# A change to a kernel

A Trainium2 kernel in Tile. Each change is traced through the code before it is run; then its result is given, and at the end why.

## The inputs

From the reference program:

~~~python
kernel_name = 'mk_gnn_preln_d1_gnn_r8_e49cb8'
_drawn_inputs = setup_inputs
def setup_inputs(seed: int=0):
    np.random.seed(seed)
    _w = jnp.asarray
    def _rec_inputs():
        import jax
        import jax.numpy as jnp
        _gk = jax.random.key(seed)
        x = -0.0003713 + 1 * jax.random.normal(jax.random.fold_in(_gk, 1), (6250, 256), jnp.float32)
        src = jax.random.randint(jax.random.fold_in(_gk, 2), (100000,), 0, 6250, jnp.int32)
        dst = jax.random.randint(jax.random.fold_in(_gk, 3), (100000,), 0, 6250, jnp.int32)
        _o = jnp.argsort(dst, stable=True)
        src = src[_o]
        dst = dst[_o]
        return (x, src, dst)
    x, src, dst = _rec_inputs()
    def _L0_gnn_setup():
        import jax, jax.numpy as jnp
        import numpy as np
        N = 6250
        E = 100000
        C = 256
        NOUT = 64
        NL = 4
        def _glorot(key, shape):
            fan_in, fan_out = (shape[-2], shape[-1])
            lim = np.sqrt(6.0 / (fan_in + fan_out)).astype(np.float32)
            return jax.random.uniform(key, shape, jnp.float32, -lim, lim)
        key = jax.random.key(seed)
        ks = jax.random.split(key, 16)
        inp = {'x': jax.random.normal(ks[0], (N, C), jnp.float32), 'src': jax.random.randint(ks[1], (E,), 0, N, jnp.int32), 'dst': jax.random.randint(ks[2], (E,), 0, N, jnp.int32), 'W1s': _glorot(ks[3], (NL - 1, C, C)), 'b1s': jax.random.normal(ks[4], (NL - 1, C), jnp.float32) * 0.01, 'W2s': _glorot(ks[5], (NL - 1, C, C)), 'b2s': jax.random.normal(ks[6], (NL - 1, C), jnp.float32) * 0.01, 'W3s': _glorot(ks[7], (NL - 1, C, C)), 'b3s': jax.random.normal(ks[8], (NL - 1, C), jnp.float32) * 0.01, 'cW1': _glorot(ks[9], (C, C)), 'cb1': jax.random.normal(ks[10], (C,), jnp.float32) * 0.01, 'cW2': _glorot(ks[11], (C, NOUT)), 'cb2': jax.random.normal(ks[12], (NOUT,), jnp.float32) * 0.01, 'cW3': _glorot(ks[13], (NOUT, C)), 'cb3': jax.random.normal(ks[14], (C,), jnp.float32) * 0.01}
        return inp
    _L0_gnn_all = _L0_gnn_setup()
    _L0_gnn_in = {k: v for k, v in _L0_gnn_all.items() if k in ('W1s', 'b1s', 'W2s', 'b2s', 'W3s', 'b3s', 'cW1', 'cb1', 'cW2', 'cb2', 'cW3', 'cb3')}
    del _L0_gnn_all
    return {'x': x, 'src': src, 'dst': dst, 'L0_gnn_W1s': _L0_gnn_in['W1s'], 'L0_gnn_b1s': _L0_gnn_in['b1s'], 'L0_gnn_W2s': _L0_gnn_in['W2s'], 'L0_gnn_b2s': _L0_gnn_in['b2s'], 'L0_gnn_W3s': _L0_gnn_in['W3s'], 'L0_gnn_b3s': _L0_gnn_in['b3s'], 'L0_gnn_cW1': _L0_gnn_in['cW1'], 'L0_gnn_cb1': _L0_gnn_in['cb1'], 'L0_gnn_cW2': _L0_gnn_in['cW2'], 'L0_gnn_cb2': _L0_gnn_in['cb2'], 'L0_gnn_cW3': _L0_gnn_in['cW3'], 'L0_gnn_cb3': _L0_gnn_in['cb3']}
def setup_inputs(seed=0):
    import zlib
    import numpy as np
    out = dict(_drawn_inputs(seed))
    spreads = {}
    factors = {'x': 36.531,
     'L0_gnn_b1s': 64.0,
     'L0_gnn_b2s': 39.015,
     'L0_gnn_b3s': 29.823,
     'L0_gnn_cb1': 200.0,
     'L0_gnn_cb2': 200.0,
     'L0_gnn_cb3': 200.0}
    for name, (base, spread) in spreads.items():
        noise = np.random.default_rng([zlib.crc32(name.encode()), seed]).standard_normal(out[name].shape)
        drawn = base * np.exp(spread * noise) if base else spread * noise
        out[name] = jnp.asarray(drawn.astype(out[name].dtype))
    for name, factor in factors.items():
        out[name] = (out[name] * factor).astype(out[name].dtype)
    return out
~~~

## The kernel

This version passes the check below. Parts that the changes do not touch are left out, as marked.

~~~python
from contextlib import ExitStack
import concourse.bass as bass
import concourse.tile as tile
from concourse import mybir
from concourse.masks import make_identity
from concourse._compat import with_exitstack
F32 = mybir.dt.float32
I32 = mybir.dt.int32
U8 = mybir.dt.uint8
F32R = mybir.dt.float32r
BF16 = mybir.dt.bfloat16
AF = mybir.ActivationFunctionType
OP = mybir.AluOpType
PSUM = bass.MemoryType.PSUM
DRAM = bass.MemoryType.DRAM
P = 128
@with_exitstack
def any_edges(
    ctx: ExitStack,
# ... lines 20 to 33 left out
    cW3: bass.AP,
    cb3: bass.AP,
    out: bass.AP,
):
    nc = tc.nc
    N, C = x.shape
    (E,) = src.shape
    NLAYER = W1s.shape[0]
    NOUT = cW2.shape[1]
    EPS = 1e-5
    KC = C // P
    NT = -(-N // P)
    LAST = N - (NT - 1) * P
# ... lines 47 to 51 left out
    AHEAD = 8
    GN = 4
    groups = [(t, min(GN, NT - t)) for t in range(0, NT, GN)]
    const = ctx.enter_context(tc.tile_pool(name="const", bufs=1))
    dram = ctx.enter_context(tc.tile_pool(name="dram", bufs=1, space=DRAM))
# ... lines 57 to 69 left out
    slots = dram.tile([P * NSLOT, 1], I32, name="slots")
    tables = [dram.tile([N + 1, C], F32, name=f"table{l}") for l in range(NLAYER + 1)]
    for tb in tables:
        nc.scalar.dma_start(out=tb[N:N + 1, :], in_=zrow)
    def rows_io(ap, t0, n, sb, load):
        whole = n if t0 + n < NT or LAST == P else n - 1
        if whole:
            d = ap[t0 * P:(t0 + whole) * P, :].rearrange("(t p) c -> p t c", p=P)
            s = sb[:, :whole, :]
            nc.sync.dma_start(out=s if load else d, in_=d if load else s)
        if whole < n:
            d = ap[(t0 + whole) * P:N, :]
            s = sb[:LAST, whole, :]
            nc.sync.dma_start(out=s if load else d, in_=d if load else s)
    def load_x(pool, t0, n):
        xt = pool.tile([P, GN, C], F32, name="xt", bufs=3)
        if t0 + n == NT and LAST < P:
            nc.vector.memset(xt[:, n - 1, :], 0.0)
        rows_io(x, t0, n, xt, True)
        return xt
    acc3 = acc.rearrange("p (t c) -> p t c", c=C)
    def norm_relu(pool):
        for t0, n in groups:
            xt = load_x(pool, t0, n)
            for i in range(n):
                stats = pool.tile([P, nc.vector.BN_STATS_DIM], F32, name="stats")
                nc.vector.bn_stats(stats, xt[:, i, :])
# ... lines 97 to 103 left out
                nc.vector.tensor_scalar(h, xt[:, i, :], mv[:, 0:1], rstd[:, 0:1],
                                        op0=OP.subtract, op1=OP.mult)
                nc.scalar.activation(acc3[:, t0 + i, :], h, AF.Relu)
            rows_io(tables[0], t0, n, acc3[:, t0:t0 + n, :], False)
    with tc.tile_pool(name="prep", bufs=1) as prep, tc.tile_pool(
        name="norm", bufs=2
    ) as norm, tc.tile_pool(
        name="prep_ps", bufs=2, space=PSUM
    ) as pps, tc.tile_pool(name="prep_ps1", bufs=1, space=PSUM) as pps1:
        fill = prep.tile([P, NSLOT], I32, name="fill")
        nc.vector.memset(fill, N * P)
# ... lines 115 to 121 left out
        nc.vector.memset(src_i, N)
# ... lines 123 to 146 left out
        before = prep.tile([P, P], F32, name="before")
        nc.vector.tensor_scalar(before, before_i, 0.0, None, op0=OP.is_gt)
# ... lines 149 to 153 left out
        for b in range(NB):
            nc.vector.tensor_scalar(eq[:, b, :], hi, float(b), None, op0=OP.is_equal,
                                    op1=OP.add, accum_out=cnt[:, b:b + 1])
# ... lines 157 to 159 left out
        nc.vector.tensor_scalar(tiles_i, tot, float(P - 1), None, op0=OP.add)
        nc.vector.tensor_scalar(tiles_i, tiles_i, 7, None, op0=OP.arith_shift_right)
        tiles = prep.tile([P, NB], F32, name="tiles")
        nc.vector.tensor_copy(tiles, tiles_i)
        ends = prep.tile([P, NB], F32, name="ends")
        nc.vector.tensor_tensor_scan(ends, ones_row[:, :NB], tiles, 0.0, op0=OP.mult, op1=OP.add)
        base = prep.tile([P, NB], F32, name="base")
        nc.vector.tensor_sub(base, ends, tiles)
        nc.vector.tensor_scalar(base, base, float(P), -1.0, op0=OP.mult, op1=OP.add)
        prior = pps1.tile([P, NB], F32, name="prior")
        nc.tensor.matmul(prior, before, cnt, start=True, stop=True)
# ... lines 171 to 174 left out
        nc.vector.tensor_scalar(tt_i[:NB], tot_t[:NB], float(P - 1), None, op0=OP.add)
# ... lines 176 to 184 left out
        for s in range(0, NSLOT, 512):
            w = min(512, NSLOT - s)
            row = pps1.tile([1, 512], F32, name="row")
            nc.tensor.matmul(row[:, :w], ones[:NT, :1], begun[:NT, s:s + w], start=True, stop=True)
            nc.vector.tensor_scalar(off[:, s:s + w], row[:, :w], -1.0, float(C),
                                    op0=OP.add, op1=OP.mult)
        rank = prep.tile([P, EC], F32, name="rank")
        nc.vector.memset(rank, 0.0)
        for b in range(NB):
            run = pps.tile([P, EC], F32, name="run")
            nc.vector.tensor_tensor_scan(run, ones_row, eq[:, b, :], base[:, b:b + 1],
                                         op0=OP.mult, op1=OP.add)
            nc.vector.copy_predicated(rank, eq[:, b, :], run)
        slot = prep.tile([P, EC], I32, name="slot")
# ... lines 199 to 201 left out
        nc.vector.tensor_scalar(slot, slot, 7, None, op0=OP.arith_shift_right)
        addr = prep.tile([P, EC], I32, name="addr")
        nc.vector.scalar_tensor_tensor(addr, lane, float(NSLOT), slot, op0=OP.mult, op1=OP.add)
        scatters = []
        for c in range(EC):
            st = nc.gpsimd.indirect_dma_start(
                out=slots[:, :],
                out_offset=bass.IndirectOffsetOnAxis(ap=addr[:, c:c + 1], axis=0),
# ... lines 210 to 212 left out
            tc.declare_no_dep(st.ins, group="scatter", reason="each edge has a slot of its own")
            tc.add_to_no_dep_group("scatter", st.ins)
            scatters.append(st.ins)
        norm_relu(norm)
        held = prep.tile([P, NSLOT], I32, name="held")
# ... lines 218 to 224 left out
        nc.vector.tensor_scalar(idx, held, 7, None, op0=OP.arith_shift_right)
# ... lines 226 to 228 left out
    wpool = ctx.enter_context(tc.tile_pool(name="weights", bufs=1))
# ... lines 230 to 247 left out
    for l in range(NLAYER):
        layers.append((
# ... lines 250 to 253 left out
    cw3 = wpool.tile([NOUT, C], F32, name="cw3")
    nc.scalar.dma_start(out=cw3, in_=cW3)
    head = (load_w("cw1", cW1), load_b("cb1", cb1), load_w("cw2", cW2), load_b("cb2", cb2),
            cw3, load_bcast("cb3", cb3))
    work = ctx.enter_context(tc.tile_pool(name="work", bufs=2))
    gath = ctx.enter_context(tc.tile_pool(name="gath", bufs=24))
    hots = ctx.enter_context(tc.tile_pool(name="hots", bufs=AHEAD + 4))
    ps_e = ctx.enter_context(tc.tile_pool(name="ps_e", bufs=3, space=PSUM))
    ps_m = ctx.enter_context(tc.tile_pool(name="ps_m", bufs=5, space=PSUM))
    def aggregate(table):
        rows, hot, at = {}, {}, {}
        def ready(j):
            rows[j] = gath.tile([P, C], F32, name="rows")
            nc.gpsimd.indirect_dma_start(
                out=rows[j], out_offset=None, in_=table[:, :],
                in_offset=bass.IndirectOffsetOnAxis(ap=idx[:, j:j + 1], axis=0),
            )
            hot[j] = hots.tile([P, P], F32, name="hot")
            nc.vector.tensor_scalar(hot[j], iota_lo, lo[:, j:j + 1], None, op0=OP.is_equal)
        with tc.manual_schedule(engines={mybir.EngineType.DVE}):
            for j in range(AHEAD):
                ready(j)
            for j in range(NTILE):
# ... lines 277 to 281 left out
                if j + AHEAD < NTILE:
                    ready(j + AHEAD)
                sums = ps_e.tile([P, C], F32, name="sums")
                nc.tensor.matmul(sums, hot.pop(j), rows.pop(j), start=True, stop=True)
                dest = acc[:, bass.ds(at[j % GR], C)]
                nc.vector.tensor_tensor(dest, dest, sums, OP.add)
    def dense(hin, k, w, b, m, width, name):
        mc = -(-m // P)
        mp = min(m, P)
        ht = work.tile([P, KC, GN * P], F32, name=name)
# ... lines 292 to 298 left out
    def mlp(weights, mid, table):
        w1, b1, w2, b2, w3, b3 = weights
        for t0, n in groups:
            width = n * P
            ht = work.tile([P, KC, GN * P], F32, name="ht")
# ... lines 304 to 311 left out
            if table is None:
                xt = load_x(work, t0, n)
                nc.gpsimd.tensor_tensor(xt[:, :n, :], xt[:, :n, :],
                                        b3[:, None, :].to_broadcast([P, n, C]), OP.add)
                o = work.tile([P, GN, C], F32, name="o")
            for i in range(0, n, 2):
                m = min(2, n - i)
                ps = ps_m.tile([P, 2, C], F32, name="ps")
                for q in range(m):
                    cols = slice((i + q) * P, (i + q + 1) * P)
                    if table is None:
                        nc.tensor.matmul(ps[:, q, :], h2[:mid, 0, cols], w3, start=True, stop=True)
                    else:
                        for c in range(KC):
                            nc.tensor.matmul(ps[:, q, :], h2[:, c, cols], w3[:, c, :],
                                             start=(c == 0), stop=(c == KC - 1))
                if table is None:
                    nc.vector.tensor_tensor(o[:, i:i + m, :], ps[:, :m, :], xt[:, i:i + m, :], OP.add)
                else:
                    nc.vector.tensor_tensor(acc3[:, t0 + i:t0 + i + m, :], ps[:, :m, :],
                                            b3[:, None, :].to_broadcast([P, m, C]), OP.add)
            if table is None:
                rows_io(out, t0, n, o, False)
            else:
                rows_io(table, t0, n, acc3[:, t0:t0 + n, :], False)
    for l in range(NLAYER):
        aggregate(tables[l])
        mlp(layers[l], C, tables[l + 1])
    aggregate(tables[NLAYER])
    mlp(head, NOUT, None)
@with_exitstack
def sorted_edges(
    ctx: ExitStack,
# ... lines 345 to 359 left out
    cW3: bass.AP,
    cb3: bass.AP,
    out: bass.AP,
):
    nc = tc.nc
    N, C = x.shape
    (E,) = src.shape
    NLAYER = W1s.shape[0]
    NOUT = cW2.shape[1]
    EPS = 1e-5
    KC = C // P
    NT = -(-N // P)
    LAST = N - (NT - 1) * P
# ... lines 373 to 376 left out
    W = 512
    AHEAD = 3
    BATCH = 4
    Q = P // 4
    TS = 9
    T = 2 * TS
    CUT = (3, 5)
    ROUNDS = [(3, 3), (4, 4), (0, 5), (1, 6), (2, 7), (None, 8)]
# ... lines 385 to 392 left out
    assert gone[-2] == panels[-1] and sorted(
        b + i for b, n in gone[:-2] + gone[-1:] + panels for i in range(n)) == list(range(NT))
    NQ = len(gone)
    PW = 4 * T
    left = [T * sum(n for _, n in gone[:q]) for q in range(NQ + 1)]
    const = ctx.enter_context(tc.tile_pool(name="const", bufs=1))
    dram = ctx.enter_context(tc.tile_pool(name="dram", bufs=1, space=DRAM))
    ps_g = ctx.enter_context(tc.tile_pool(name="ps_g", bufs=1, space=PSUM))
    ps_m = ctx.enter_context(tc.tile_pool(name="ps_m", bufs=2, space=PSUM))
    XY = const.tile([P, NT, 2 * C], F32R, name="XY")
    ident = const.tile([P, P], F32, name="ident")
    clT = const.tile([P, 2, GSUB, NSUB - S0], BF16, name="clT")
    cT, loT = clT[:, 0], clT[:, 1]
    idx = const.tile([P, left[NQ]], I32, name="idx")
    rel = const.tile([P, left[NQ]], F32, name="rel")
    colf = const.tile([P, P], F32, name="colf")
    cols = const.tile([P, HW], BF16, name="cols")
# ... lines 410 to 415 stand in the diff
        whole = n if t0 + n < NT or LAST == P else n - 1
        if whole:
            d = ap[t0 * P:(t0 + whole) * P, :].rearrange("(t p) c -> p t c", p=P)
            s = sb[:, :whole, :]
            nc.sync.dma_start(out=s if load else d, in_=d if load else s)
        if whole < n:
            for r0, r1 in ((0, LAST // 16 * 16), (LAST // 16 * 16, LAST)):
                d = ap[(t0 + whole) * P + r0:(t0 + whole) * P + r1, :]
                s = sb[r0:r1, whole, :]
                nc.sync.dma_start(out=s if load else d, in_=d if load else s)
    def load_w(name, ap, pool, queue, **kw):
        k = ap.shape[0] // P
        w = pool.tile([P, k, ap.shape[1]], F32, name=name, **kw)
        queue.dma_start(out=w, in_=ap.rearrange("(k p) n -> p k n", p=P))
        return w
    def load_biases(pool):
        R = 3 * NLAYER + 2
        rows = pool.tile([R, C], F32, name="brows", bufs=1)
        nc.gpsimd.memset(rows, 0.0)
        r = 0
        for ap in (b1s, cb1, b2s, b3s, cb2):
            n, c = ap.shape if len(ap.shape) == 2 else (1, ap.shape[0])
            nc.scalar.dma_start(out=rows[r:r + n, :c], in_=ap if len(ap.shape) == 2
# ... lines 439 to 441 left out
        def turn():
            ps = ps_m.tile([P, W], F32, name="ps")
            for k in range(KC):
                nc.tensor.transpose(ps[:, k * R:(k + 1) * R], rows[:, k * P:(k + 1) * P],
                                    ident[:R, :R])
            nc.scalar.copy(bias, ps[:, :KC * R].rearrange("p (k r) -> p k r", k=KC))
        n = NLAYER + 1
        return turn, ([bias[:, :, l] for l in range(n)],
                      [bias[:, :, n + l] for l in range(NLAYER)] + [bias[:, :, R - 1]],
                      [bias[:, :, n + NLAYER + l] for l in range(NLAYER)])
    def fused(pool, w3_aps, w1_aps):
        loaded = []
        def load(l):
            if l < NLAYER:
                loaded.append((load_w("w3", w3_aps[l], pool, nc.scalar, bufs=2),
# ... lines 457 to 459 left out
        yield
        for l in range(NLAYER):
            w3, w1 = loaded[l]
            w3t = pool.tile([P, KC, C], F32, name="w3t", bufs=1)
            for k in range(KC):
                ps = ps_m.tile([P, W], F32, name="ps")
                for i in range(KC):
                    nc.tensor.transpose(ps[:, i * P:(i + 1) * P], w3[:, i, k * P:(k + 1) * P],
                                        ident)
                nc.scalar.copy(w3t[:, k, :], ps[:, :C])
            b3b = pool.tile([P, KC, P], F32, name="b3b", bufs=1)
            nc.gpsimd.tensor_copy(b3b, b3[l][:, :, None].to_broadcast([P, KC, P]))
            yield
            w = pool.tile([P, KC + 1, C], F32, name="w31", bufs=1)
            for i in range(KC + 1):
                ps = ps_m.tile([P, W], F32, name="ps")
                for k in range(KC):
                    left = w3t[:, k, i * P:(i + 1) * P] if i < KC else b3b[:, k, :]
                    nc.tensor.matmul(ps[:, :C], left, w1[:, k, :], start=(k == 0),
                                     stop=(k == KC - 1))
                nc.scalar.copy(w[:, i, :], ps[:, :C])
            nc.sync.dma_start(out=w31d[l], in_=w.rearrange("p k c -> p (k c)"))
            load(l + 2)
            yield
    split_e = dram.tile([E + P, 2], F32, name="split_e")
    def look(pool):
# ... lines 486 to 502 left out
        yield
# ... lines 504 to 511 left out
        nc.gpsimd.tensor_scalar(edge, edge, 0.5, None, op0=OP.add)
# ... lines 513 to 516 left out
        for h in range(2):
# ... lines 518 to 521 left out
            nc.vector.tensor_scalar(junk[:NSUB, e0:e1], ps[:NSUB, :e1 - e0], low[:NSUB, 0:1], None,
                                    op0=OP.is_lt, op1=OP.add, accum_out=half[:NSUB, h:h + 1])
        at = pool.tile([P, 1], F32, name="at_f", bufs=1)
        nc.vector.tensor_tensor(at[:NSUB], half[:NSUB, 0:1], half[:NSUB, 1:2], OP.add)
        nc.vector.tensor_scalar(at[:NSUB], at[:NSUB], -1.0, float(P), op0=OP.add, op1=OP.mult)
# ... lines 527 to 537 left out
        nc.vector.scalar_tensor_tensor(two[:U, :, 0], low4[:U], 1.0, hi4[:U],
                                       op0=OP.add, op1=OP.add)
        nc.scalar.copy(two[:U, :, 1], lane[:U])
# ... lines 541 to 546 left out
        nc.gpsimd.indirect_dma_start(
            out=near_i[:NSUB, :], out_offset=None, in_=dst.rearrange("(o e) -> o e", o=1),
# ... lines 549 to 554 left out
        yield
# ... lines 556 to 561 left out
        yield
        near = pool.tile([P, NEAR], F32, name="near", bufs=1)
        nc.vector.tensor_scalar(near[:NSUB], near_i[:NSUB], low[:NSUB, 0:1], None, op0=OP.subtract)
# ... lines 565 to 569 left out
        def windows(q0, q1):
            nc.vector.tensor_scalar(starts[:, q0:q1], less[:NSUB, q0:q1], at[:NSUB, 0:1], 2.0,
                                    op0=OP.add, op1=OP.mult)
            for q in range(q0, q1):
                nc.gpsimd.indirect_dma_start(
                    out=wds[:NSUB, q, :, :].rearrange("p e t -> p (e t)"), out_offset=None,
# ... lines 576 to 579 left out
        for q0, q1, a0, a1 in ((0, 4, 11, 13), (4, 8, 13, 15), (8, 11, 15, 17)):
# ... lines 581 to 583 left out
            for q in range(q0, q1):
                nc.vector.tensor_scalar(junk[:NSUB], near[:NSUB], float(GD * q), None,
                                        op0=OP.is_lt, op1=OP.add, accum_out=less[:NSUB, q:q + 1])
            if q1 < DV:
                windows(q0, q1)
                yield
        nc.vector.tensor_scalar(less[:NSUB, DV:], less[:NSUB, DV:], -0.5, float(NEAR // 2),
                                op0=OP.mult, op1=OP.add)
        windows(8, GSUB)
        first = pool.tile([P, GSUB + 1], F32, name="first", bufs=1)
        nc.vector.tensor_scalar(first[:NSUB], less[:NSUB], at[:NSUB, 0:1], None, op0=OP.add)
        size = pool.tile([P, GSUB], F32, name="size", bufs=1)
        nc.vector.tensor_tensor(size[:NSUB], less[:NSUB, 1:], less[:NSUB, :GSUB], OP.subtract)
        yield
        both = pool.tile([P, 2], F32, name="both", bufs=1)
        sel = pool.tile([P, NQ, PW], F32, name="near_i", bufs=1)
        some = pool.tile([P, NQ, PW], F32, name="rel", bufs=1)
# ... lines 601 to 612 left out
        nc.vector.scalar_tensor_tensor(part[:PW], spread[:PW, :, 1], float(-T), spread[:PW, :, 0],
                                       op0=OP.mult, op1=OP.add)
        for q, (b, _) in enumerate(gone):
            nc.vector.tensor_scalar(part[:PW, q:q + 1], part[:PW, q:q + 1], place[:PW, 0:1],
                                    float(T * P * b), op0=OP.add, op1=OP.add)
# ... lines 618 to 621 left out
        nc.vector.tensor_tensor(skip[:PW], part[:PW], skip[:PW], OP.subtract)
        base = pool.tile([P, NQ], F32, name="base", bufs=1)
        nc.vector.tensor_scalar(base[:PW], spread[:PW, :, 1], -1.0, None, op0=OP.add)
        gds = pool.tile([P, 2, NQ, P], I32, name="near_i", bufs=1)
        gd, gs = gds[:, 0], gds[:, 1]
        for q, (_, n) in enumerate(gone):
            for w, e in ((gd, dst), (gs, src)):
                nc.gpsimd.indirect_dma_start(
                    out=w[:n * T, q, :], out_offset=None, in_=e.rearrange("(o e) -> o e", o=1),
                    in_offset=bass.IndirectOffsetOnAxis(ap=from_i[:n * T, q:q + 1], axis=1),
                )
        yield
        H = GSUB // 4
        for q0 in range(0, GSUB, H):
# ... lines 636 to 640 left out
            for t, o in ((r, cT), (wds[:, q0:q0 + H, :, 1], loT)):
# ... lines 642 to 645 left out
                nc.scalar.copy(o[:, q0:q0 + H, :],
                               ps[:, :H * NSUB].rearrange("p (q s) -> p q s", q=H)[:, :, S0:])
            yield
        fd = pool.tile([P, NQ, P], F32, name="wds", bufs=1)
        fs = pool.tile([P, NQ, P], F32, name="near", bufs=1)
        for q, (_, n) in enumerate(gone):
            nc.vector.tensor_scalar(fd[:n * T, q, :], gd[:n * T, q, :], base[:n * T, q:q + 1], None,
                                    op0=OP.subtract)
            nc.vector.scalar_tensor_tensor(fd[:n * T, q, :], colf[:n * T], skip[:n * T, q:q + 1],
                                           fd[:n * T, q, :], op0=OP.is_ge, op1=OP.mult)
            nc.scalar.copy(fs[:n * T, q, :], gs[:n * T, q, :])
        for t, o in ((fd, rel), (fs, idx)):
            ps = ps_m.tile([P, W], F32, name="ps")
            for q, (_, n) in enumerate(gone):
                nc.tensor.transpose(ps[:, left[q]:left[q + 1]], t[:n * T, q, :],
                                    ident[:n * T, :n * T])
            if o is rel:
                nc.vector.tensor_scalar(o, ps[:, :left[NQ]], -1.0, None, op0=OP.add)
            else:
                nc.vector.tensor_copy(o, ps[:, :left[NQ]])
        yield
# ... lines 667 to 673 left out
        nc.vector.tensor_scalar(size[:NSUB, 0:1], less[:NSUB, GSUB:], less[:NSUB, 0:1],
                                float(TS * P), op0=OP.subtract, op1=OP.is_gt)
        nc.vector.tensor_scalar(size[:NSUB, 1:2], less[:NSUB, Q // GD:Q // GD + 1],
                                less[:NSUB, 0:1], float(CUT[1] * P), op0=OP.subtract, op1=OP.is_gt)
        nc.vector.tensor_scalar(size[:NSUB, 2:3], less[:NSUB, Q // GD:Q // GD + 1],
                                less[:NSUB, 0:1], float(CUT[0] * P), op0=OP.subtract, op1=OP.is_lt)
# ... lines 680 to 684 left out
        nc.vector.tensor_reduce(total, bad[:1, :4], axis=mybir.AxisListType.X, op=OP.add)
        nc.vector.tensor_scalar(good, total, 0.0, None, op0=OP.is_equal)
        yield
    def normed(pool, ps_t, ps_z):
# ... lines 689 to 695 left out
        def load(t0):
# ... lines 697 to 700 left out
            rows_io(x, t0, n, xs[t0], True)
# ... lines 702 to 721 left out
        def turn(s):
            n = pairs[s][1]
            hs = h.pop(s)
# ... lines 725 to 730 left out
            nc.scalar.copy(ht[s][:, :, :n * P],
                           pt.rearrange("p (c n) -> p c n", c=KC)[:, :, :n * P])
        def times(s):
            n = pairs[s][1]
            t = ht.pop(s)
# ... lines 736 to 740 left out
        def high(s):
            i0, n = pairs[s]
            v = zp[s][:, :n * C].rearrange("p (i c) -> p i c", c=C)
            nc.scalar.copy(XY[:, i0:i0 + n, :C], v)
            zs[s] = pool.tile([P, 2, C], F32, name="zs", bufs=3)
            nc.scalar.copy(zs[s][:, :n, :], v)
        def low(s):
            i0, n = pairs[s]
            nc.vector.tensor_tensor(XY[:, i0:i0 + n, C:],
                                    zp.pop(s)[:, :n * C].rearrange("p (i c) -> p i c", c=C),
                                    XY[:, i0:i0 + n, :C].bitcast(F32), OP.subtract)
        def keep(s):
            i0, n = pairs[s]
            rows_io(tables[0], i0, n, zs.pop(s), False)
        for t0 in range(0, 4 * G, G):
            load(t0)
        yield
        for s in range(G):
            moments(s)
        yield
        for s in range(len(pairs) + 5):
            for lag, f in ((3, high), (0, scale), (1, turn), (2, times), (-G, moments), (3, low),
                           (5, keep)):
                if 0 <= s - lag < len(pairs) and (f is not moments or s - lag >= G):
# ... lines 765 to 767 left out
            yield
    with tc.manual_schedule():
        with tc.tile_pool(name="prep", bufs=2) as prep, tc.tile_pool(
            name="ps_t", bufs=2, space=PSUM
        ) as ps_t, tc.tile_pool(name="ps_z", bufs=2, space=PSUM) as ps_z:
            looked = look(prep)
            next(looked)
            rows = normed(prep, ps_t, ps_z)
            next(rows)
# ... lines 777 to 779 left out
            ahead_w = fused(prep, [W3s[l] for l in range(NLAYER)],
                            [W1s[l + 1] for l in range(NLAYER - 1)] + [cW1])
            next(ahead_w)
            next(looked)
# ... lines 784 to 786 left out
            next(looked)
            next(rows)
            turn_biases()
            for _ in ahead_w:
                pass
            for i, _ in enumerate(rows):
                if i < 3 or i % 2 == 0:
                    next(looked, None)
            for _ in looked:
                pass
        work = ctx.enter_context(tc.tile_pool(name="work", bufs=1))
        mat = {}
        weights = {}
        def load_weights(l):
            w2 = load_w("w2", W2s[l] if l < NLAYER else cW2, work, nc.sync)
            if l < NLAYER:
# ... lines 803 to 811 stand in the diff
            weights[l] = w2, w3
        batches = [(p, s, q0) for p, (b0, n) in enumerate(panels)
                   for s in range(2 * b0, 2 * (b0 + n)) for q0 in range(0, GSUB, BATCH)]
        hot = {}
        pairs = {}
        def pair(hots, k):
            if k < len(batches):
                s = batches[k][1]
                pairs[s] = hots.tile([P, 2, GSUB, 2], BF16, name="pairs", bufs=3)
                nc.scalar.copy(pairs[s], clT[:, :, :, s - S0, None].to_broadcast([P, 2, GSUB, 2]))
        def one_hot(o, values, which, n):
            shape = [P, BATCH, n // 2, 2]
            nc.vector.tensor_tensor(
                o.rearrange("p q (n t) -> p q n t", t=2),
                values.rearrange("p (n t) -> p n t", t=2)[:, None, :, :].to_broadcast(shape),
                which[:, :, None, :].to_broadcast(shape), OP.is_equal)
        def low_hot(hots, k):
            if k < len(batches):
                p, s, q0 = batches[k]
                lo = hots.tile([P, BATCH, P], BF16, name="lo", bufs=2)
                one_hot(lo, lanes, pairs[s][:, 1, q0:q0 + BATCH, :], P)
                hot[k] = [lo]
        def high_hot(hots, k):
            if k < len(batches):
                p, s, q0 = batches[k]
                hi = hots.tile([P, BATCH, HW], BF16, name="hi", bufs=2)
                one_hot(hi, cols, pairs[s][:, 0, q0:q0 + BATCH, :], HW)
                hot[k].append(hi)
        def build(hots, ats, ps_b):
            each = GSUB // BATCH
            pair(hots, 0)
            low_hot(hots, 0)
            high_hot(hots, 0)
            step = 0
            for k, (p, s, q0) in enumerate(batches):
                i, half = divmod(s - 2 * panels[p][0], 2)
                if half == 0 and q0 == 0:
                    at = ats.tile([P, NT, P], U8, name="at", bufs=2)
                lo, hi = hot.pop(k)
                if q0 == 0:
                    pair(hots, k + each)
                for q in range(0, BATCH, 2):
                    if q == 0:
                        low_hot(hots, k + 1)
                    elif q == 2:
                        high_hot(hots, k + 1)
# ... lines 858 to 865 left out
                    if step % 4:
                        nc.scalar.copy(o, v)
                    else:
                        nc.vector.tensor_copy(o, v)
                    if half and q0 + q + 2 == GSUB:
                        own = at[:, panels[p][0] + i, :]
                        nc.vector.tensor_tensor(own, own, ident, OP.add)
                        nc.sync.dma_start(out=mats[p][:, i, :], in_=at.rearrange("p h d -> p (h d)"))
                    yield
        CH = 7
        def fetch(l, p):
            n = panels[p][1]
            c = len(mat.setdefault((l, p), [])) * P
            at = chunks.tile([P, 4, CH * P], U8, name="at", bufs=4)
            nc.sync.dma_start(out=at[:, :n, :], in_=mats[p][:, :, c:c + CH * P])
            mat[l, p].extend(at[:, :n, j * P:(j + 1) * P] for j in range(CH))
        due, now, free = [], [0], [0]
        def later(n, fn):
            due.append((now[0] + n, fn))
        def tick():
            now[0] += 1
            run = [f for t, f in due if t <= now[0]]
# ... lines 888 to 899 stand in the diff
                bring()
        def bring():
            while wanted and lent[0] < BACK:
                l, j = wanted.pop(0)
                lent[0] += 1
                z = work.tile([P, 1, C], F32, name="back", bufs=BACK)
                if j == NT - 1 and LAST < P:
                    nc.vector.memset(z, 0.0)
                rows_io(tables[l + 1], j, 1, z, True)
                def back(j=j, z=z):
                    split(j, 1, z)
                    later(1, given)
                later(5, back)
        def given():
            lent[0] -= 1
            bring()
        def mlp(l, b0, n, h1, hurry):
            w = n * P
            end = l == NLAYER
            mid = NOUT if end else C
            mp = min(mid, P)
            start = max(now[0] + 2 - hurry, free[0])
            free[0] = start + (5 + (n + 1) // 2 if hurry else 8)
            h2 = []
            def second(i):
                if i == 0:
                    h2.append(work.tile([P, KC, W], F32, name="h2"))
                ps = ps_m.tile([P, W], F32, name="ps")
                for c in range(KC):
                    nc.tensor.matmul(ps[:mp, :w], weights[l][0][:, c, i * P:i * P + mp],
                                     h1[:, c, :w], start=(c == 0), stop=(c == KC - 1))
                later(2, lambda: nc.scalar.activation(h2[0][:mp, i, :w], ps[:mp, :w], AF.Relu,
                                                      bias=b2[l][:mp, i:i + 1]))
            def third(i):
# ... lines 934 to 940 stand in the diff
                    nc.vector.tensor_tensor(xt[:, :m, :], xt[:, :m, :],
                                            w3[1][:, None, :].to_broadcast([P, m, C]), OP.add)
                ps = ps_m.tile([P, W], F32, name="ps")
                for q in range(m):
                    nodes = slice((i + q) * P, (i + q + 1) * P)
                    o = ps[:, q * C:(q + 1) * C]
                    if end:
                        nc.tensor.matmul(o, h2[0][:mp, 0, nodes], w3[0], start=True, stop=True)
                    else:
                        for c in range(KC):
                            nc.tensor.matmul(o, h2[0][:, c, nodes], w3[:, c, :],
# ... lines 952 to 967 stand in the diff
                    else:
                        for j in blocks:
                            reload(l, j)
                    if sum(1 for k, _ in kept if k == l) == NT:
                        layers[l + 1].begin(now[0])
                        later(1, lambda: load_weights(l + 1))
                later(3 - hurry, store)
            def at(t, fn):
                due.append((t, fn))
            for i in range(-(-mid // P)):
                at(start + i, lambda i=i: second(i))
            for i in range(0, n, 2):
                at(start + 5 - hurry + i // 2, lambda i=i: third(i))
        class Gathered:
            def __init__(self, l):
# ... lines 983 to 985 left out
                self.blocks = [(b, n, i, left[q] + i * T)
                               for q, (b, n) in enumerate(gone) for i in range(n)
                               if l == 0 or (b, n) != panels[-1]]
                self.own = {}
                self.visits = [(g, rounds) for g in range(len(self.blocks)) for rounds in VISITS[l > 0]]
                self.n = len(self.visits)
                self.rows = {}
                self.upto = [0]
                for _, rounds in self.visits:
                    self.upto.append(self.upto[-1] + 2 * len(self.tiles(rounds)))
            @staticmethod
            def tiles(rounds):
                return sorted({k for r in rounds for k in ROUNDS[r] if k is not None})
            def begin(self, t):
                self.first = when[t] + LEAD
                self.pace = (when[self.end] - self.first) / (self.upto[-1] - self.upto[1])
            def send(self, upto):
                while self.sent < min(upto, self.n):
                    g, rounds = self.visits[self.sent]
                    if rounds[0] == 0:
                        b, _, i, _ = self.blocks[g]
                        z = work.tile([P, 1, C], F32, name="own", bufs=3)
                        if b + i == NT - 1 and LAST < P:
                            nc.vector.memset(z, 0.0)
                        rows_io(tables[self.l], b + i, 1, z, True)
# ... lines 1011 to 1021 stand in the diff
            def advance(self):
                if self.first is None:
                    return
                self.send(self.done + ahead[self.l > 0])
                while self.done < self.n and when[min(now[0], len(units))] >= self.first + (
                        self.upto[self.done + 1] - self.upto[1]) * self.pace:
                    self.add()
                    self.send(self.done + ahead[self.l > 0])
            def one_hots(self, v):
                g, rounds = self.visits[v]
# ... lines 1032 to 1038 stand in the diff
                            nc.vector.tensor_tensor(
                                hot[:, i, :, :],
                                colf[:, None, i * Q:(i + 1) * Q].to_broadcast([P, 2, Q]),
                                rel[:, o + k:o + k + TS + 1:TS, None].to_broadcast([P, 2, Q]),
                                OP.is_equal)
            def add(self):
                v = self.done
                g, rounds = self.visits[v]
                b, n, i, _ = self.blocks[g]
                if rounds[0] == 0:
                    self.sums = ps_g.tile([P, W], F32, name="sums")
                if v == 0:
                    self.one_hots(0)
                end = rounds[-1] == len(ROUNDS) - 1
# ... lines 1053 to 1063 stand in the diff
                if end:
# ... lines 1065 to 1071 stand in the diff
                def turn():
                    if g % 2 == 0:
                        self.pt = ps_g.tile([P, KC, 2 * P], F32, name="pt")
                    i = g % 2
                    for c in range(KC):
                        nc.tensor.transpose(self.pt[:, c, i * P:(i + 1) * P],
                                            u[:, c * P:(c + 1) * P], ident)
                    if i == 1 or g == n - 1:
                        for c in range(KC):
                            nc.scalar.activation(h1[:, c, (g - i) * P:(g + 1) * P],
                                                 self.pt[:, c, :(i + 1) * P], AF.Relu,
                                                 bias=b1[self.l][:, c:c + 1])
                    if g == n - 1:
                        mlp(self.l, b, n, h1, b == gone[-1][0])
                later(2 if b == gone[-1][0] else 3, turn)
        EARLY = 8
        PRE = (GSUB * panels[0][1] + EARLY) // 2
        last = [len(panels) - 1 - (l == 0) for l in range(NLAYER + 1)]
        units = [(0, -1, j) for j in range(PRE)] + [
            (l, p, j) for l in range(NLAYER + 1) for p in range(last[l] + 1) for j in range(NT)]
        ahead = [2, 3]
        LEAD, TAIL = 75, 8
        ends = [PRE + NT * sum(k + 1 for k in last[:l + 1]) for l in range(NLAYER + 1)]
        when = [0.0]
        for l, p, _ in units:
            beside = panels[p + 1][1] / 3 if l == 0 and p >= 0 else 0
            when.append(when[-1] + (panels[p][1] + 2 + beside if p >= 0 else 7))
        VISITS = [[[0, 1, 2], [3, 4, 5]], [[0, 1, 2], [3, 4, 5]]]
        layers = [Gathered(l) for l in range(NLAYER + 1)]
        ready, ring = [PRE], {}
        def prepare(u):
            while ready[0] < min(u, len(units)):
                l, p, j = units[ready[0]]
                if l and late is None:
                    return
                if j % CH == 0:
                    while len(mat.get((l, p), ())) < min(NT, j + 3 * CH):
# ... lines 1109 to 1112 left out
                a = rings.tile([P, W], F32R, name="a")
                o = a[:, :n * P].rearrange("p (i d) -> p i d", i=n)
                if l == 0 or j % 2 == 0:
                    nc.scalar.copy(o, mat[l, p][j])
# ... lines 1117 to 1120 left out
        def product(l, p, ps_a, beside):
            b0, n = panels[p]
            w = n * P
            agg = [ps_a.tile([P, W], F32, name="agg") for _ in range(KC)]
            for j in range(NT):
# ... lines 1126 to 1128 left out
                prepare(u + 1 + AHEAD)
                if beside is not None:
                    goal = goals[u - PRE]
                    while built[0] < goal:
                        next(beside)
                        built[0] += 1
                a = ring.pop(u)
# ... lines 1136 to 1141 left out
                if p == last[l]:
                    used.add((l, j))
                    reload(l, j)
            h1 = work.tile([P, KC, W], F32, name="h1", bufs=2)
            hurry = p == last[l]
            for c in range(KC):
                if hurry and c:
                    nc.vector.tensor_scalar(h1[:, c, :w], agg[c][:, :w], b1[l][:, c:c + 1], 0.0,
                                            op0=OP.add, op1=OP.max)
                else:
                    nc.scalar.activation(h1[:, c, :w], agg[c][:, :w], AF.Relu,
                                         bias=b1[l][:, c:c + 1])
            mlp(l, b0, n, h1, hurry)
        load_weights(0)
        total = GSUB * sum(n for _, n in panels)
        built, goals = [0], []
        for l, p, j in units[PRE:PRE + NT * (last[0] + 1)]:
            need = GSUB * sum(n for _, n in panels[:p + 1])
            front = (GSUB * panels[p + 1][1]) * min(j + 1, NT - 2 * CH - 3) // (NT - 2 * CH - 3)
            even = GSUB * panels[0][1] + EARLY + (
                total - GSUB * panels[0][1] - EARLY) * (p * NT + j + 1) // ((last[0] + 1) * NT - 2)
            goals.append(min(total, max(need + front, even)))
        late = None
        chunks = ctx.enter_context(tc.tile_pool(name="chunks", bufs=1))
# ... lines 1166 to 1172 stand in the diff
            layers[0].begin(0)
            layers[0].send(ahead[0])
            beside = build(hots, ats, ps_b)
            while now[0] < PRE:
                for _ in range(2):
                    next(beside)
                    built[0] += 1
                tick()
                layers[0].advance()
                if built[0] == GSUB * panels[0][1]:
                    for _ in range(3):
                        fetch(0, 0)
            for p in range(last[0] + 1):
# ... lines 1186 to 1193 stand in the diff
                product(l, p, ps_a, None)
        while due:
            tick()
            layers[NLAYER].advance()
@with_exitstack
def kernel_body(
    ctx: ExitStack,
    tc: tile.TileContext,
    x: bass.AP,
    src: bass.AP,
    dst: bass.AP,
    W1s: bass.AP,
    b1s: bass.AP,
    W2s: bass.AP,
# ... lines 1208 to 1214 left out
    cW3: bass.AP,
    cb3: bass.AP,
    out: bass.AP,
):
    nc = tc.nc
    keep = ctx.enter_context(tc.tile_pool(name="keep", bufs=1))
    good = keep.tile([1, 1], I32, name="good")
    rest = (x, src, dst, W1s, b1s, W2s, b2s, W3s, b3s, cW1, cb1, cW2, cb2, cW3, cb3, out)
# ... lines 1223 to 1230 left out
def kernel(**inputs):
# ... lines 1232 to 1236 left out
    for name in _INS:
        a = _np.ascontiguousarray(inputs[name])
        arrays[f"in_{name}_dram"] = a
        args.append(nc.dram_tensor(f"in_{name}_dram", a.shape, mybir.dt.from_np(a.dtype), kind="ExternalInput").ap())
    shape, dtype = _OUT
    args.append(nc.dram_tensor("out_0_dram", shape, mybir.dt.from_np(_np.dtype(dtype)), kind="ExternalOutput").ap())
# ... lines 1243 to 1246 left out
~~~

## The check

Each version is built for the chip and then run in the instruction-level simulator with its race detector on. The run must end, and the outputs must be finite and agree with the reference within bounds. A version can fail by a data race, a semaphore race, a deadlock, NaN or inf, wrong values, a read of memory that it has not written, or a refusal by the build. The simulator fills memory that was never written with NaN and refuses most reads of bytes that still belong to an earlier tile. Tile gives a tile its slot at its first write; tiles of one tag take their slots in the order in which the code first writes them, while other ready work may be reordered; a deadlock over slots is found when the kernel is built. The race detector takes semaphore waits and drains, with what follows from them, as order. Queue order serves between TensorE's matmuls and transposes, except in the row-tile case below; on another engine it does not order a compute instruction's write after an earlier compute instruction's read, whatever the distance. It also counts as data races, when nothing orders them, two engines on one PSUM bank and 32-partition quadrant, reads included; two matmuls from different row tiles of one tiling mode into one bank and quadrant; and two Pool instructions in which different Q7 cores both read or both write the same 16 partitions, the cores being counted from each operand's start partition. A wait on an engine's compute instruction covers its earlier compute instructions. Most reads of SBUF or PSUM bytes last written under another tensor's name are refused, padding included.

## Change 1, to the kernel above

~~~diff
--- before.py
+++ after.py
@@ -410,6 +410,7 @@
     lanes = const.tile([P, P], BF16, name="lanes")
     eps = const.tile([P, 1], F32, name="eps")
     tables = [dram.tile([N, C], F32, name=f"table{l}") for l in range(NLAYER + 1)]
+    thirds = [dram.tile([N, 3 * C], BF16, name=f"thirds{l}") for l in range(1, NLAYER + 1)]
     w31d = [dram.tile([P, (KC + 1) * C], F32, name=f"w31_{l}") for l in range(NLAYER)]
     mats = [dram.tile([P, n, NT * P], U8, name=f"mat{p}") for p, (_, n) in enumerate(panels)]
     def rows_io(ap, t0, n, sb, load):
@@ -803,9 +804,9 @@
                 w3 = work.tile([P, KC + 1, C], F32, name="w3")
                 nc.sync.dma_start(out=w3.rearrange("p k c -> p (k c)"), in_=w31d[l])
             else:
-                w3 = late.tile([NOUT, C], F32, name="cw3", bufs=1)
-                nc.sync.dma_start(out=w3, in_=cW3)
-                row = late.tile([P, C], F32, name="cb3r", bufs=1)
+                w3 = work.tile([P, KC + 1, C], F32, name="w3")
+                nc.sync.dma_start(out=w3[:NOUT, 0, :], in_=cW3)
+                w3, row = w3[:NOUT, 0, :], w3[:, 1, :]
                 nc.sync.dma_start(out=row, in_=bass.AP(tensor=cb3.tensor, offset=cb3.offset,
                                                        ap=[[0, P], [1, C]]))
                 w3 = (w3, row)
@@ -888,12 +889,44 @@
             due[:] = [(t, f) for t, f in due if t > now[0]]
             for f in run:
                 f()
+            one_step()
         used, kept, wanted, lent = set(), set(), [], [0]
         BACK = 3
         def split(j, m, z):
             nc.scalar.copy(XY[:, j:j + m, :C], z[:, :m, :])
             later(1, lambda: nc.vector.tensor_tensor(XY[:, j:j + m, C:], z[:, :m, :],
                                                      XY[:, j:j + m, :C].bitcast(F32), OP.subtract))
+        thirding, waiting = [], []
+        def in_thirds(l, j, z, of):
+            tri = work.tile([P, 1, 3 * C], BF16, name="tri", bufs=2)
+            t = [tri[:, 0, i * C:(i + 1) * C] for i in range(3)]
+            nc.scalar.copy(t[0], z)
+            yield
+            left = work.tile([P, C], F32, name="left", bufs=1)
+            nc.vector.tensor_tensor(left, z, t[0], OP.subtract)
+            yield
+            nc.scalar.copy(t[1], left)
+            yield
+            nc.vector.tensor_tensor(t[2], left, t[1], OP.subtract)
+            rows_io(thirds[l - 1], j, 1, tri, False)
+        def one_step():
+            for a in list(thirding):
+                a[1] += 1
+                if next(a[0], True):
+                    thirding.remove(a)
+            if waiting and (not thirding or thirding[-1][1] > 1):
+                a = waiting.pop(0)
+                job = in_thirds(*a)
+                next(job)
+                thirding.append([job, 1, a[3]])
+        def finish_thirds(upto):
+            while any(a[-1] <= upto for a in thirding + waiting):
+                one_step()
+        made = [0]
+        def rows_tile():
+            made[0] += 1
+            finish_thirds(made[0] - 3)
+            return work.tile([P, 2, C], F32, name="zz", bufs=3)
         def reload(l, j):
             if (l, j) in used and (l, j) in kept and l < NLAYER:
                 wanted.append((l, j))
@@ -934,7 +967,7 @@
                 m = min(2, n - i)
                 w3 = weights[l][1]
                 if end:
-                    xt = late.tile([P, 2, C], F32, name="xt", bufs=3)
+                    xt = late.tile([P, 2, C], F32, name="xt", bufs=2)
                     if b0 + i + m == NT and LAST < P:
                         nc.vector.memset(xt[:, m - 1, :], 0.0)
                     rows_io(x, b0 + i, m, xt, True)
@@ -952,16 +985,20 @@
                                              start=(c == 0), stop=(c == KC - 1))
                 v = ps[:, :m * C].rearrange("p (q c) -> p q c", c=C)
                 if end:
-                    z = late.tile([P, 2, C], F32, name="z", bufs=2)
+                    z = rows_tile()
                     later(2, lambda: nc.vector.tensor_tensor(z[:, :m, :], v, xt[:, :m, :], OP.add))
                     later(4, lambda: rows_io(out, b0 + i, m, z, False))
                     return
-                z = work.tile([P, 2, C], F32, name="zz", bufs=3)
+                z = rows_tile()
+                of = made[0]
                 later(2, lambda: nc.vector.tensor_tensor(
                     z[:, :m, :], v, w3[:, KC:, :].to_broadcast([P, m, C]), OP.add))
                 def store():
+                    blocks = range(b0 + i, b0 + i + m)
+                    waiting.extend((l + 1, j, z[:, j - b0 - i, :], of) for j in blocks)
+                    if hurry:
+                        finish_thirds(of)
                     rows_io(tables[l + 1], b0 + i, m, z, False)
-                    blocks = range(b0 + i, b0 + i + m)
                     kept.update((l, j) for j in blocks)
                     if all((l, j) in used for j in blocks):
                         split(b0 + i, m, z)
@@ -1011,11 +1048,15 @@
                         self.own[g] = z
                     for k in self.tiles(rounds):
                         for h in range(2):
-                            t = gath.tile([P, C], F32, name="rows")
+                            if self.l:
+                                t = gath.tile([P, 3 * C], BF16, name="rows")
+                            else:
+                                t = gath.tile([P, C], F32, name="rows")
                             self.rows[g, h, k] = t
                             o = self.blocks[g][3] + h * TS + k
                             nc.gpsimd.indirect_dma_start(
-                                out=t, out_offset=None, in_=tables[self.l][:, :],
+                                out=t, out_offset=None,
+                                in_=thirds[self.l - 1][:, :] if self.l else tables[0][:, :],
                                 in_offset=bass.IndirectOffsetOnAxis(ap=idx[:, o:o + 1], axis=0),
                             )
                     self.sent += 1
@@ -1032,7 +1073,7 @@
                 o = self.blocks[g][3]
                 self.hots = {}
                 for r in rounds:
-                    hot = work.tile([P, 2, 2, Q], F32, name="hot", bufs=6)
+                    hot = gath.tile([P, 2, 2, Q], BF16 if self.l else F32, name="hot", bufs=6)
                     for i, k in enumerate(ROUNDS[r]):
                         if k is not None:
                             self.hots[r, i] = hot[:, i, :, :]
@@ -1053,11 +1094,19 @@
                 for r in rounds:
                     for h in range(2):
                         for m, k in enumerate(ROUNDS[r]):
-                            if k is not None:
-                                nc.tensor.matmul(
-                                    self.sums[(2 * h + m) * Q:(2 * h + m + 1) * Q, :C],
-                                    self.hots[r, m][:, h, :], self.rows[g, h, k], start=(r == 0),
-                                    stop=(r == (len(ROUNDS) - 2 if m == 0 else len(ROUNDS) - 1)))
+                            if k is None:
+                                continue
+                            o = self.sums[(2 * h + m) * Q:(2 * h + m + 1) * Q, :]
+                            t = self.rows[g, h, k]
+                            stop = r == (len(ROUNDS) - 2 if m == 0 else len(ROUNDS) - 1)
+                            if self.l:
+                                nc.tensor.matmul(o, self.hots[r, m][:, h, :], t[:, :2 * C],
+                                                 start=(r == 0), stop=False)
+                                nc.tensor.matmul(o[:, :C], self.hots[r, m][:, h, :], t[:, 2 * C:],
+                                                 start=False, stop=stop)
+                            else:
+                                nc.tensor.matmul(o[:, :C], self.hots[r, m][:, h, :], t,
+                                                 start=(r == 0), stop=stop)
                 self.done += 1
                 if self.done < self.n:
                     self.one_hots(self.done)
@@ -1065,7 +1114,11 @@
                     self.finish(b, n, i, self.sums, self.own.pop(g))
             def finish(self, b, n, g, sums, own):
                 u = work.tile([P, C], F32, name="u", bufs=1)
-                later(1, lambda: nc.vector.tensor_tensor(u, sums[:, :C], own[:, 0, :], OP.add))
+                def gather_up():
+                    nc.vector.tensor_tensor(u, sums[:, :C], own[:, 0, :], OP.add)
+                    if self.l:
+                        nc.vector.tensor_tensor(u, sums[:, C:], u, OP.add)
+                later(1, gather_up)
                 if g == 0:
                     self.h1 = work.tile([P, KC, W], F32, name="h1", bufs=2)
                 h1 = self.h1
@@ -1166,7 +1219,7 @@
         with tc.tile_pool(name="hots", bufs=1) as hots, tc.tile_pool(
             name="ats", bufs=1
         ) as ats, tc.tile_pool(name="rings", bufs=AHEAD + 2) as rings, tc.tile_pool(
-            name="gath", bufs=24
+            name="gath", bufs=18
         ) as gath, tc.tile_pool(
             name="ps_a", bufs=2, space=PSUM
         ) as ps_a, tc.tile_pool(name="ps_b", bufs=2, space=PSUM) as ps_b:
@@ -1186,8 +1239,8 @@
                 product(0, p, ps_a, beside)
             assert next(beside, None) is None and built[0] == total
         late = ctx.enter_context(tc.tile_pool(name="late", bufs=1))
-        rings = ctx.enter_context(tc.tile_pool(name="rings2", bufs=AHEAD + 4))
-        gath = ctx.enter_context(tc.tile_pool(name="gath2", bufs=26))
+        rings = ctx.enter_context(tc.tile_pool(name="rings2", bufs=AHEAD + 3))
+        gath = ctx.enter_context(tc.tile_pool(name="gath2", bufs=22))
         ps_a = ctx.enter_context(tc.tile_pool(name="ps_a2", bufs=4, space=PSUM))
         for l in range(1, NLAYER + 1):
             for p in range(last[l] + 1):
~~~

### Trace

1. The hunks, in order.
- `thirds`: one DRAM tensor of [N, 3C] BF16 for each layer above 0.
- `load_weights`: the head's w3 and its bias row move from `late` to the `work` tag "w3".
- `tick` now calls `one_step()`. New are `in_thirds` (tags "tri" bufs=2 and "left" bufs=1), `one_step`, `finish_thirds` and `rows_tile` (tag "zz" bufs=3).
- `third`: "xt" goes to bufs=2, both z tiles come from `rows_tile`, and `store` queues the blocks for splitting.
- `send`: "rows" is [P, 3C] BF16 above layer 0 and gathers from `thirds`.
- `one_hots`: "hot" moves to `gath` and is BF16 above layer 0.
- `add`: two matmuls per one-hot into the bank `sums`, 2C then C columns wide.
- `finish`: `gather_up` has two adds.
- Pool sizes: `gath` 24 to 18, `rings2` one slot less, `gath2` 26 to 22.

2. `thirds` shapes. N=6250 gives NT=49 and LAST=6250-48*128=106. `rows_io(thirds[l - 1], j, 1, tri, False)` stores [P, 1, 768] for j=0..47. For j=48 it stores rows 0..95 and 96..105. Is a gathered row left unwritten? Every block of a stored group enters `waiting`, so each row is written if its job ends. The shapes close.

3. Head weights. `w3, row = w3[:NOUT, 0, :], w3[:, 1, :]` evaluates its right side first. The two DMAs write column blocks 0 and 1, and these are the only ones the head reads. The slot was last read by layer NLAYER-1's `third` closures and their adds. `later(1, lambda: load_weights(l + 1))` is queued only when the kept count reaches NT, inside the last `store`, after those adds. Closed.

4. Matmul operands. The hot is [P, 32] BF16 and the moving operand is [P, 512] BF16, so the output is 512 fp32 columns, exactly one 2 KiB bank. Does one quadrant's start clear another's bits? The outputs begin at partitions 0, 32, 64 and 96, and the Trainium skill (PSUM) puts the clear at bank × quadrant. At r=0 the 512-column matmul starts each quadrant, and the C-column matmul that follows has start=False and adds onto set bits. Columns 0..255 collect piece 0 plus piece 2, and 256..511 collect piece 1. The stop flag at the end stands only on the matmul of the low half; the skill says last_mm has no observable effect on hardware. `gather_up` reads one PSUM operand per instruction and adds both halves. The numbers close.

5. Split arithmetic. t0=bf16(z), left=z-t0, t1=bf16(left), t2=bf16(left-t1). Three 8-bit significands carry about fp32 precision, and the one-hot is exact in BF16. The values close.

6. "zz" reuse. Can tile n be written before the jobs of tile n-3 have read theirs? A non-hurried group makes its tiles at ticks s+5 and s+6, with `free[0]` 8 later. Four-block groups give creation ticks a, a+1, a+8, a+9. Tile 4, made at a+9, calls `finish_thirds(1)`. Tile 1 was stored at a+3, so its jobs are queued by then and are drained before tile 4's write at a+11. A hurried group of three or four blocks spaces by 7, which still leaves the store earlier. Closed.

7. Queue mechanics of `one_step`. Each call raises every job's count and advances it once, oldest first. It then starts one more if `not thirding or thirding[-1][1] > 1`. A started job has already passed its first yield and enters with count 1. `store` puts m=2 blocks, A and B, into `waiting` together.
- call 1: A starts. ACT writes tri_A piece 0; count 1.
- call 2: A to count 2. DVE writes left_A. The test is 2 > 1, so B starts and ACT writes tri_B piece 0.
- call 3: A to count 3. ACT copies left_A into t1_A. B to count 2: `left = work.tile([P, C], F32, name="left", bufs=1)` and DVE writes left_B. If a third block waits, it starts too.
- call 4: A to count 4: DVE runs `tensor_tensor(t[2], left, t[1], OP.subtract)`, which reads left_A.

8. Is there one slot for two live "left" tiles? Yes. left_A is read in call 4 and left_B is first written in call 3, with bufs=1. left_B's write needs the slot freed by all accessors of left_A, the call-4 subtract among them. Both instructions are on VectorE, and the write is emitted first.

9. Could the scheduler move the call-4 subtract ahead? All of this code stands inside `with tc.manual_schedule():`, which opens before the "prep" pools and has no `engines` restriction. `work`, `store`, `tick` and the layer loops are indented under it, so the DVE order is the written one. The VectorE queue is strict FIFO (the Trainium skill, PSUM page, "Engine vs sequencer instructions"). The write of left_B waits for a release that depends on a subtract queued behind it. That is a cycle.

10. Does any path avoid the overlap? `finish_thirds` only calls `one_step` repeatedly, giving the same sequence. Only blocks queued one by one would avoid it, and `store` queues m blocks at once, with m=2 for every full pair. The panel list is left out, but the four-row PSUM width and `min(2, n - i)` are written for groups of two and more blocks. The first stored pair of layer 0 is enough.

11. "tri" in the same sequence. With a third block C, call 3 puts tri_C's copy on ACT before A's last write on DVE. That copy waits for A's store. A's t1 copy precedes it on ACT, so within the calls of step 7 this edge alone is only a stall. Three live "tri" tiles show that the start test lets jobs run closer than the buffers suppose.

12. Remaining places. "rows" in `gath` at 18: layer 0 sends ahead[0]=2 visits beyond the one consumed. Rounds 0..2 use k={3,4,0,5}, 8 tiles; rounds 3..5 use {1,6,2,7,8}, 10 tiles. `self.send(self.done + ahead[...])` runs after `self.done += 1`, so at most two visits, 18 tiles, are live. In `gath2`, ahead[1]=3 visits with `VISITS[1]` need up to 10+8+10=28 tiles against 22. The later gathers are on Pool and only wait for matmuls already placed or to be placed on PE; PE does not wait for those later gathers, so this stalls without a cycle. The SBUF total cannot be formed from the printed lines.

13. Weighing. Values, shapes and banks close. The single "left" slot with two interleaved jobs forms a cycle on VectorE in the written order, met at the first stored pair of blocks in layer 0. It does not depend on timing. The forecast is a deadlock over slots, found when the kernel is built.

Verdict before the run: it deadlocks (chance of passing: 6 in 100).

### Result

The version deadlocked.

~~~text
DeadlockException: Deadlock detected!
Tile left_3076 (needed by I-3077, InstTensorTensor from kernel.py::906) is waiting for a slot of tag 'left' (without tag= or offset=, a tile's tag is its name) of pool 'work' (bufs=1); all of that tag's slots are held by left_3052.
Tile tri_3078 (needed by I-3079, InstTensorCopy from kernel.py::903) is waiting for a slot of tag 'tri' (without tag= or offset=, a tile's tag is its name) of pool 'work' (bufs=2); all of that tag's slots are held by tri_3034, tri_3054.
Tile rows_3318 (needed by I-3321, InstDMACopy from kernel.py::1057) is waiting for a slot of tag 'rows' (without tag= or offset=, a tile's tag is its name) of pool 'gath' (bufs=18); all of that tag's slots are held by rows_2906, rows_2910, rows_2914, rows_2918, rows_2922, rows_2926, rows_2930, rows_2934, rows_3101, rows_3105, rows_3109, rows_3113, rows_3117, rows_3121, rows_3125, rows_3129, rows_3133, rows_3137.
If the tiles on a line above must be live at the same time, raise bufs= for their tag or give some of them another tag.
  line 1296, in kernel: with tile.TileContext(nc) as tc:
~~~

## Trying a fix

Steps 7 to 9 found this fault. `left_3052` is left_A and `left_3076`, needed by I-3077, is left_B, of bufs=1. `tri_3078` is the third block's, `rows_3318` queues behind. The start test `> 1` must become `> 2`; more "left" slots would leave "tri" crowded.

~~~diff
--- before.py
+++ after.py
@@ -915,5 +915,5 @@
                 if next(a[0], True):
                     thirding.remove(a)
-            if waiting and (not thirding or thirding[-1][1] > 1):
+            if waiting and (not thirding or thirding[-1][1] > 2):
                 a = waiting.pop(0)
                 job = in_thirds(*a)
~~~

B now starts in call 3, and writes left_B in call 4 after A's last subtract. C starts in call 5, after A's store is written, so one "left" and two "tri" slots suffice with every such wait pointing backward. Four blocks take eight calls of starts, matching the eight-tick spacing, and `finish_thirds` drains the rest. Remaining risks are "rows" at 22 slots in `gath2`, and the moved "hot" tiles, on paths the deadlock hid. Chance of passing: 70 in 100.

The patched version passed the check.

The run confirms the patch for the check; the patched version was not run on a chip. It cures the fault: A's subtract is now issued before left_B's write. The patch gives up the start of jobs one call apart, and nothing else of the change. The cause says the test "must become `> 2`"; the run shows that this suffices, not that "left" with more slots would fail, which was not tried. "rows" passed at 18 and 22 slots.

## Why change 1 failed

A slot is freed only after all accessors of its tile, and a write that waits for it must not stand, in its engine's queue, ahead of one of them or of anything that one of them still needs. That is how Tile releases slots; the message shows only which tile holds the slot. Before the change these lines had no staged jobs and no "left" or "tri" tiles: `store` wrote the rows to `tables` and passed blocks on to `split` or `reload`.

On a chip. The build stops while the instructions are being ordered, so no program exists and nothing reaches a chip.

The trace in hindsight. Steps 7 to 9 decided the case and hold. The tile numbers fit step 11's three live "tri" tiles; whether these are only a stall without the "left" cycle is not run, since the patched version also starts a third job later. Step 12's 8 + 10 = 18 tiles match the two runs of held "rows" ids, and the patched version passed with 18 and 22 slots, so that line of the message was a consequence. Step 10 rested partly on the left-out panel list, and that the very first stored pair is the one that stops is not shown. The first failure left the values, banks and "zz" reuse of steps 4 to 6 open; the patched version, which keeps those lines, passed the check with them.

To carry over. Where staged jobs are interleaved one step per call under a manual schedule, write out the calls for one job more than a tag has slots. Then check that the write which must wait for a slot does not stand, in its engine's queue, ahead of a remaining access to the tile that holds the slot, or of anything that this access waits for on any engine.
